# A change to a kernel

A Trainium2 kernel in raw Bass. Each change is traced through the code before it is run; then its result is given, and at the end why.

## The inputs

From the reference program:

~~~python
kernel_name = 'mk_xattn_ffn_d4_seqx_r8_631e70'
~~~

The reference program's inputs, by name, type and shape:

~~~text
x: float32 [64, 64, 128]
ctx_1024: float32 [64, 64, 128]
mask_Bx1xSxS2_ff0: float32 [64, 1, 64, 64]
L0_xattn_wq: float32 [128, 128]
L0_xattn_bq: float32 [128]
L0_xattn_wk: float32 [128, 128]
L0_xattn_bk: float32 [128]
L0_xattn_wv: float32 [128, 128]
L0_xattn_bv: float32 [128]
L0_xattn_wo: float32 [128, 128]
L0_xattn_bo: float32 [128]
L0_xattn_time_decay: float32 []
L0_ffn_router_w: float32 [8, 128]
L0_ffn_w1: float32 [8, 128, 512]
L0_ffn_w2: float32 [8, 512, 128]
L1_ffn_gate_w: float32 [8, 128]
L1_ffn_gate_b: float32 [8]
L1_ffn_W1: float32 [8, 128, 512]
L1_ffn_b1: float32 [8, 512]
L1_ffn_W2: float32 [8, 512, 128]
L1_ffn_b2: float32 [8, 128]
L2_xattn_wq: float32 [128, 16, 8]
L2_xattn_wk: float32 [128, 16, 8]
L2_xattn_wv: float32 [128, 16, 8]
L2_xattn_wo: float32 [16, 8, 128]
L2_ffn_weight: float32 [128, 128]
L2_ffn_bias: float32 [128]
L3_xattn_W_qa: float32 [8, 128, 128]
L3_xattn_b_qa: float32 [8, 128]
L3_xattn_W_ka: float32 [8, 128, 128]
L3_xattn_b_ka: float32 [8, 128]
L3_xattn_W_va: float32 [8, 128, 128]
L3_xattn_b_va: float32 [8, 128]
L3_xattn_W_qt: float32 [8, 128, 128]
L3_xattn_b_qt: float32 [8, 128]
L3_xattn_W_kt: float32 [8, 128, 128]
L3_xattn_b_kt: float32 [8, 128]
L3_xattn_W_vt: float32 [8, 128, 128]
L3_xattn_b_vt: float32 [8, 128]
L3_xattn_W_o: float32 [8, 128, 128]
L3_xattn_b_o: float32 [8, 128]
L3_xattn_W_ffn: float32 [8, 128, 128]
L3_xattn_b_ffn: float32 [8, 128]
L3_xattn_gamma: float32 [8, 128]
L3_xattn_beta: float32 [8, 128]
L3_xattn_gating_factor: float32 [8]
L3_ffn_scale: float32 [128]
L3_ffn_centroids: float32 [8, 128]
L3_ffn_up_w: float32 [8, 128, 512]
L3_ffn_down_w: float32 [8, 256, 128]
~~~

## The kernel

This version passes the check below. Parts that the changes do not touch are left out, as marked.

~~~python
from contextlib import ExitStack
import concourse.bass as bass
from concourse import mybir
ALU = mybir.AluOpType
ACT = mybir.ActivationFunctionType
F32 = mybir.dt.float32
AX_X = mybir.AxisListType.X
NT = 32
NBK = 8
NEG = -1000000000.0
MAGIC = 12582912.0
SQ = ["L0q", "L0k", "L0v", "L0o", "L2q", "L2k", "L2v", "L2o", "qa", "qar", "ka", "kar", "qt", "qtr", "kt", "ktr",
      "va", "vt", "o3", "ffn3"]
COL = ["bq0", "bk0", "qa", "qar", "ka", "kar", "qt", "qtr", "kt", "ktr", "gamma", "beta", "gf", "td"]
ROW = ["bv0", "bo0", "bv3", "bo3", "bffn3", "b2ffn", "scale3"]
SM = ["r0", "r1", "c3", "gb", "revi", "nh"]
CST = {"ident": 128, "ones": 128, "tri": 128, "cos": 128, "sin": 128, "dist": 64, "causal": 64, "km8": 4, "km16": 2, "jm": 4, "DS": 128, "DG": 1, "e0": 16, "e1": 16}
class Queue:
    def __init__(self, name):
        self.name = name
        self.ops = []
        self.sem = None
        self.count = 0
class Plan:
    def __init__(self, nc, ctx):
        self.nc = nc
        self.ctx = ctx
        self.q = {n: Queue(n) for n in ("pe", "act", "dve", "pool", "sp")}
        self.at = {}
    def phase(self, name):
        for n, q in self.q.items():
            if n != "sp":
                q.sem = self.ctx.enter_context(self.nc.semaphore(f"{name}_{n}"))
                q.count = 0
    def dma_sem(self, name):
        return self.ctx.enter_context(self.nc.semaphore(name))
    def op(self, eng, f, *a, w=(), m=None, **kw):
        q = self.q[eng]
        inc = None
        if m is not None:
            assert m not in self.at, m
            q.count += 1
            inc = (q.sem, 1)
            self.at[m] = (q.sem, q.count)
        q.ops.append((f, a, kw, tuple(w), inc))
    def dma(self, f, out, in_, sem, m, n, w=()):
        self.at[m] = (sem, 16 * n)
        self.q["sp"].ops.append((f, (out, in_), {}, tuple(w), (sem, 16)))
# ... lines 49 to 61 left out
def build(nc, x, ctx_in, mask, wsq, cols, rows, smalls, consts, wq2, w1a, w2a, w1b, w2b, b1, b2, upw, dnw, out):
    with ExitStack() as es:
        def sb(name, shape, dt=F32):
            return es.enter_context(nc.sbuf_tensor(name, shape, dt))
        def psum(name, n):
            return es.enter_context(nc.psum_tensor(name, [128, n], F32))
        P = Plan(nc, es)
        V, S, G, T = nc.vector, nc.scalar, nc.gpsimd, nc.tensor
        def pe(f, *a, **k):
            P.op("pe", f, *a, **k)
        def act(f, *a, **k):
            P.op("act", f, *a, **k)
        def dve(f, *a, **k):
            P.op("dve", f, *a, **k)
        before = []
        def pool(f, *a, w=(), m=None, **k):
            key = m or f"pool.{len(before)}"
            P.op("pool", f, *a, w=tuple(w) + tuple(before[-1:]), m=key, **k)
            before.append(key)
        def link(eng, prefix, first=()):
            state = [0, list(first)]
            def go(f, *a, w=(), m=None, **k):
                key = m or f"{prefix}.{state[0]}"
                P.op(eng, f, *a, w=tuple(state[1]) + tuple(w), m=key, **k)
                state[0] += 1
                state[1] = [key]
                return key
            return go
        X = sb("X", [128, NT, 128])
        CT = sb("CT", [128, NT * 128])
        W = sb("W", [128, len(SQ), 128])
        C = sb("C", [128, len(COL)])
        R = sb("R", [128, len(ROW), 128])
        M = sb("M", [128, len(SM), 8])
        K = {n: sb("k_" + n, [128, c]) for n, c in CST.items()}
        big1 = sb("big1", [128, 4096])
        big2 = sb("big2", [128, 4096])
        B1 = sb("B1", [128, 8, 4])
        B2 = sb("B2", [8, 128])
        dec = sb("dec", [128, 64])
        ratio = sb("ratio", [128, 4])
        km16t = sb("km16t", [128, 2])
        ny = sb("ny", [128, 8])
        csq = sb("csq", [128, 8])
        wdT = sb("wdT", [128, 128])
        xn = [sb(f"xn{i}", [128, 128]) for i in range(6)]
        xnT = [sb(f"xnT{i}", [128, 128]) for i in range(4)]
        stt_ = [sb(f"st{i}", [128, 6]) for i in range(4)]
        mv = [sb(f"mv{i}", [128, 2]) for i in range(4)]
        rs = [sb(f"rs{i}", [128, 1]) for i in range(4)]
        ve = [sb(f"ve{i}", [128, 1]) for i in range(4)]
        uni = sb("uni", [128, 12288])
        Qx = sb("Qx", [128, 2048])
        bqm = sb("bqm", [128, 4])
        jm2 = sb("jm2", [128, 4])
        Kx = [uni[:, 512 + 512 * i:1024 + 512 * i] for i in range(2)]
        sS = [uni[:, 1536 + 1024 * i:2560 + 1024 * i] for i in range(2)]
        PT = [uni[:, 3584 + 1024 * i:4608 + 1024 * i] for i in range(2)]
        Vb = [sb(f"Vb{i}", [128, 288])[:, :] for i in range(4)]
        O = [uni[:, 6208 + 128 * i:6336 + 128 * i] for i in range(2)]
        OT = [uni[:, 6464 + 128 * i:6592 + 128 * i] for i in range(2)]
        mx = [uni[:, 6720 + 16 * i:6736 + 16 * i] for i in range(2)]
        rd = [uni[:, 6752 + 16 * i:6768 + 16 * i] for i in range(2)]
        U = [uni[:, 6784 + 1024 * i:7808 + 1024 * i] for i in range(2)]
        ab = [uni[:, 8832 + 1024 * i:9856 + 1024 * i] for i in range(2)]
        ty = [uni[:, 10880 + 128 * i:11008 + 128 * i] for i in range(4)]
        hS = [uni[:, 2048 * i:2048 * (i + 1)].rearrange("p (c n) -> p c n", c=4) for i in range(2)]
        bxn = [uni[:, 4096 + 512 * i:4608 + 512 * i].rearrange("p (t d) -> p t d", t=4) for i in range(2)]
# ... lines 130 to 137 left out
        SP = {}
        for L, n in (("F0", 11), ("F1", 5)):
            SP[L] = (nc.dram_tensor(f"{L}_xbuf", (8 * n * 128 + 8192, 128), F32).ap(),
                     nc.dram_tensor(f"{L}_ybuf", (8 * n * 128 + 128, 128), F32).ap())
# ... lines 142 to 147 left out
        zero = sb("zero", [128, 1024])
        b0, b1p, b2p = psum("b0", 512), psum("b1", 512), psum("b2", 512)
        bS = psum("bS", 1024)
        bP = psum("bP", 1024)
        b7 = psum("b7", 512)
        HB = [b2p[:, :], bS[:, 0:512], bS[:, 512:1024], b7[:, :]]
        YB = [bP[:, 0:512], bP[:, 512:1024]]
        ident, ones, tri = K["ident"], K["ones"], K["tri"]
        def w_(n):
            i = SQ.index(n)
            return W[:, i, :]
        def col(n):
            i = COL.index(n)
            return C[:, i:i + 1]
        def row(n):
            return R[:, ROW.index(n), :]
        def sm(n):
            return M[:, SM.index(n), :]
        ld = P.dma_sem("ld")
        ldn = [0]
        loads = [(K[n][:, :], consts[n]) for n in CST] + [
# ... lines 169 to 172 left out
        mv_ = mask.rearrange("b o q k -> (b o q) k").rearrange("(t p) k -> p t k", p=128)
        for i, (o, s_) in enumerate(loads):
            P.dma(nc.sync.dma_start, o, s_, ld, "ld.const", len(loads))
        ldx = P.dma_sem("ldx")
        cin = big2[:, :].rearrange("p (t d) -> p t d", t=NT)
        for q in range(2):
            P.dma(nc.sync.dma_start, cin[:, 16 * q:16 * q + 16, :], cv[:, 16 * q:16 * q + 16, :], ldx, "ld.ctx", 2)
        ldy = P.dma_sem("ldy")
        P.dma(nc.sync.dma_start, X[:, :, :], xv, ldy, "ld.x", 2)
        P.dma(nc.sync.dma_start, wdT[:, :], wq2, ldy, "ld.x", 2)
        prev = [()]
        def begin(name):
            lasts = []
            for n, q in P.q.items():
                if n != "sp" and q.sem is not None and q.count:
                    key = f"end.{n}.{name}"
                    P.at[key] = (q.sem, q.count)
                    lasts.append(key)
            P.phase(name)
            for n in P.q:
                P.q[n].ops.append((None, (), {}, tuple(lasts), None))
            prev[0] = tuple(lasts)
        def layernorm(k, src, dst, r, w=(), free=()):
            statistics(k, src, r, w, free)
            normalise(k, src, dst, r)
        def statistics(k, src, r, w=(), free=()):
            dve(V.bn_stats, stt_[r][:, :], src, w=tuple(w) + tuple(free), m=f"{k}.st")
            dve(V.bn_aggr, mv[r][:, :], stt_[r][:, :], w=[f"{k}.st"], m=f"{k}.ag")
            dve(V.tensor_scalar, ve[r][:, :], mv[r][:, 1:2], 1e-5, None, ALU.add, w=[f"{k}.ag"], m=f"{k}.ve")
            pool(G.tensor_tensor, rs[r][:, :], ve[r][:, :], sm("nh")[:, 0:1], ALU.pow, w=[f"{k}.ve"], m=f"{k}.rs")
        def normalise(k, src, dst, r):
            dve(V.tensor_scalar, dst, src, mv[r][:, 0:1], rs[r][:, :], ALU.subtract, ALU.mult, w=[f"{k}.rs"], m=f"{k}.xn")
        def quantise(k, src, dst, n, am, w=(), free=()):
            nb = n // 32
            a, b_, c, d, e = (q[:, 0:n] for q in qv[0:5])
            def blk(t):
                return t.rearrange("p (n k) -> p n k", k=32)
            go = link("dve", f"{k}.q", first=tuple(w) + tuple(free))
            scb = am[:, 0:nb].unsqueeze(2).to_broadcast([128, nb, 32])
            go(V.tensor_reduce, am[:, 0:nb], blk(src), AX_X, ALU.max, apply_absolute_value=True)
            go(V.tensor_scalar, am[:, 0:nb], am[:, 0:nb], 1.0 / 7.5, 1e-30, ALU.mult, ALU.max)
            go(V.reciprocal, am[:, 32:32 + nb], am[:, 0:nb])
            go(V.tensor_tensor, blk(a), blk(src), am[:, 32:32 + nb].unsqueeze(2).to_broadcast([128, nb, 32]), ALU.mult)
            go(V.scalar_tensor_tensor, b_, a, -1.0, a, ALU.mult, ALU.max)
            go(V.tensor_scalar, c, b_, 2.0, -4.0, ALU.is_ge, ALU.mult)
            go(V.tensor_scalar, d, b_, 4.0, -2.0, ALU.is_ge, ALU.mult)
            go(V.scalar_tensor_tensor, b_, c, 8.0, d, ALU.add, ALU.add)
            go(V.tensor_tensor, a, a, b_, ALU.mult)
            go(V.tensor_scalar, b_, a, MAGIC, MAGIC, ALU.add, ALU.subtract)
            go(V.tensor_tensor, e, b_, a, ALU.subtract)
            go(V.scalar_tensor_tensor, a, e, 0.5, b_, ALU.is_equal, ALU.subtract)
            go(V.tensor_scalar, c, c, 0.03125, -0.125, ALU.mult, ALU.add)
            go(V.scalar_tensor_tensor, b_, d, 0.125, c, ALU.mult, ALU.add)
            go(V.tensor_tensor, a, a, b_, ALU.mult)
            return go(V.tensor_tensor, blk(dst), blk(a), scb, ALU.mult)
        begin("su")
        su = link("dve", "su.v", first=["ld.const"])
        su(V.tensor_scalar, dec[:, :], K["dist"][:, :], col("td"), -1.0, ALU.mult, ALU.mult)
        su(V.tensor_scalar, bqm[:, :], K["jm"][:, :], col("bq0"), None, ALU.mult)
        su(V.tensor_scalar, jm2[:, :], K["jm"][:, :], 8 ** -0.5, None, ALU.mult)
        su(V.tensor_tensor, csq[:, :], sm("c3"), sm("c3"), ALU.mult, m="su.csq")
        act(S.activation, ratio[:, 0:1], col("gf"), ACT.Exp, scale=-1.0, w=["ld.const"], m="su.e")
        su(V.tensor_scalar, ratio[:, 1:2], ratio[:, 0:1], 1.0, None, ALU.add, w=["su.e"])
        su(V.reciprocal, ratio[:, 2:3], ratio[:, 1:2])
        su(V.tensor_scalar, km16t[:, :], K["km16"][:, :], ratio[:, 2:3], None, ALU.mult)
        wqd = quantise("su.w", wdT[:, :], qv[5][:, 0:128], 128, rt[0][0], w=["ld.x"])
        pe(T.matmul, b7[:, 0:8], ones[:, :], csq[:, :], start=True, stop=True, w=["ld.const", "su.csq"], m="su.ny")
        su(V.tensor_copy, ny[:, :], b7[:, 0:8], w=["su.ny"], m="su.nyc")
        pe(T.transpose, b7[:, 0:128], qv[5][:, 0:128], ident[:, :], w=[wqd, "su.nyc"], m="su.wdT")
# ... lines 242 to 244 left out
        for L, n in (("F0", 11), ("F1", 5)):
            P.dma(nc.sync.dma_start, SP[L][0][0:1024 * n, :].rearrange("(p r c) d -> p r (c d)", p=128, c=8),
                  zero[:, :].unsqueeze(1).to_broadcast([128, n, 1024]), zs, "zeroed", 4, w=["su.zero"])
            P.dma(nc.sync.dma_start, SP[L][1][1024 * n:1024 * n + 128, :], zero[:, 0:128], zs, "zeroed", 4, w=["su.zero"])
        banks = [b0[:, :], b1p[:, :], b2p[:, :]]
        for g in range(8):
            bk = banks[g % 3]
            w = ["ld.ctx", "ld.const"] + ([f"su.cc{g - 3}"] if g >= 3 else [])
            for j in range(4):
                pe(T.transpose, bk[:, 128 * j:128 * j + 128], cin[:, 4 * g + j, :], ident[:, :], w=w,
                   m=f"su.ct{g}" if j == 3 else None)
            act(S.activation, CT[:, 512 * g:512 * g + 512], bk, ACT.Copy, w=[f"su.ct{g}"], m=f"su.cc{g}")
        def attention(L, kind, pending=None):
            begin(L)
            two = kind == 3
            vv = [v.rearrange("p (c b h d) -> p c b h d", c=8, b=2, h=2) if not two else
                  v[:, 0:272].rearrange("p (h b d) -> p h b d", h=8, b=2) for v in Vb]
            for i in range(4):
                if two:
                    pool(G.memset, Vb[i][:, 0:272], 1.0, m=f"{L}.vi{i}")
                else:
                    pool(G.memset, Vb[i], 0.0, m=f"{L}.vz{i}")
                    pool(G.memset, vv[i][0:64, :, :, 0, 8:9], 1.0, w=[f"{L}.vz{i}"], m=f"{L}.vy{i}")
                    pool(G.memset, vv[i][64:128, :, :, 1, 8:9], 1.0, w=[f"{L}.vy{i}"], m=f"{L}.vi{i}")
            if kind == 2:
                ldm = P.dma_sem("ldm")
                P.dma(nc.sync.dma_start, big2[:, 0:2048].rearrange("p (t k) -> p t k", t=NT), mv_, ldm, "ld.mask", 1)
            if kind == 1:
                ldw = P.dma_sem("ldw1")
                P.dma(nc.sync.dma_start, B1[:, :, :], b1, ldw, "ld.b", 2)
                P.dma(nc.sync.dma_start, b2r[:, :, :], b2.unsqueeze(0).to_broadcast([128, 8, 128]), ldw, "ld.b", 2)
            def if_(t, key, back=0):
                return [f"{L}.{key}{t - back}"] if t - back >= 0 else []
            def LN(t):
                w = []
                if pending:
                    pending[2](t)
                    w = [f"{pending[0]}.cb{2 * t + 1}"]
                statistics(f"{L}.ln{t}", X[:, t, :], t % 4, w=w + (["ld.x"] if kind == 0 else []),
                           free=if_(t, "T", 6) + (if_(t, "yb", 6) if kind == 3 else []))
            def LNb(t):
                normalise(f"{L}.ln{t}", X[:, t, :], xn[t % 6][:, :], t % 4)
            def TR(t):
                pe(T.transpose, b0[:, 0:128], xn[t % 6][:, :], ident[:, :],
                   w=[f"{L}.ln{t}.xn"] + if_(t, "Tc", 1) + (if_(t, "OTc", 5) if kind != 1 else []), m=f"{L}.T{t}")
                if kind == 1:
                    for j in range(4):
                        act(S.activation, Qx[:, 512 * (t % 4) + 128 * j:512 * (t % 4) + 128 * j + 128], b0[:, 0:128], ACT.Copy,
                            scale=K["jm"][:, j:j + 1], w=[f"{L}.T{t}"] + if_(t, "SC", 4), m=f"{L}.Tc{t}" if j == 3 else None)
                    return
                act(S.activation, xnT[t % 4][:, :], b0[:, 0:128], ACT.Copy,
                    w=[f"{L}.T{t}"] + if_(t, {0: "QK", 2: "QK", 3: "Q"}[kind], 4), m=f"{L}.Tc{t}")
            def PJ(t):
                ct = CT[:, 128 * t:128 * t + 128]
                xt = xnT[t % 4][:, :]
                if kind in (0, 2):
                    n = f"L{kind}"
                    pe(T.matmul, b1p[:, 0:128], w_(n + "k"), ct, start=True, stop=True, w=if_(t, "QTc", 1))
                    pe(T.matmul, b1p[:, 128:256], w_(n + "q"), xt, start=True, stop=True, w=[f"{L}.Tc{t}"], m=f"{L}.QK{t}")
                elif kind == 3:
                    for i, (a, b) in enumerate((("ka", ct), ("kar", ct), ("kt", ct), ("ktr", ct))):
                        pe(T.matmul, b1p[:, 128 * i:128 * i + 128], w_(a), b, start=True, stop=True,
                           w=if_(t, "rq", 1), m=f"{L}.K{t}" if i == 3 else None)
                wv = {0: "L0v", 2: "L2v"}
                for b in range(2):
                    for h in range(2):
                        rhs = ident[:, :] if kind == 1 else w_(wv[kind]) if kind != 3 else w_(("va", "vt")[h])
                        pe(T.matmul, b2p[64 * h:64 * h + 64, 128 * b:128 * b + 128], ct[:, 64 * b:64 * b + 64], rhs,
                           start=True, stop=True, w=if_(t, "Vc", 1) + (if_(t, "xr", 5) if kind != 1 else []) + (if_(t, "zb", 6) if two else []),
                           m=f"{L}.V{t}" if b == h == 1 else None)
                if kind == 3:
                    for i, (a, b) in enumerate((("qa", xt), ("qar", xt), ("qt", xt), ("qtr", xt))):
                        pe(T.matmul, b1p[:, 128 * i:128 * i + 128], w_(a), b, start=True, stop=True,
                           w=[f"{L}.Tc{t}", f"{L}.rk{t}"], m=f"{L}.Q{t}" if i == 3 else None)
                km = K["km8"][:, :].unsqueeze(2).to_broadcast([128, 4, 128])
                kx = Kx[t % 2].rearrange("p (i k) -> p i k", i=4)
                fr = if_(t, "SC", 2)
                if kind in (0, 2):
                    kin = b1p[:, 0:128].unsqueeze(1).to_broadcast([128, 4, 128])
                    if kind == 0:
                        dve(V.scalar_tensor_tensor, kx, kin, col("bk0"), km, ALU.add, ALU.mult,
                            w=[f"{L}.QK{t}"] + fr, m=f"{L}.Kx{t}")
                    else:
                        dve(V.tensor_tensor, kx, kin, km, ALU.mult, w=[f"{L}.QK{t}"] + fr, m=f"{L}.Kx{t}")
                    for j in range(4):
                        o = Qx[:, 512 * (t % 2) + 128 * j:512 * (t % 2) + 128 * j + 128]
                        act(S.activation, o, b1p[:, 128:256], ACT.Identity,
                            scale=(K["jm"] if kind == 0 else jm2)[:, j:j + 1], bias=bqm[:, j:j + 1] if kind == 0 else 0.0,
                            w=[f"{L}.QK{t}", f"{L}.Kx{t}"] + fr, m=f"{L}.QTc{t}" if j == 3 else None)
                elif kind == 1:
                    dve(V.tensor_tensor, kx, ct.unsqueeze(1).to_broadcast([128, 4, 128]), km, ALU.mult,
                        w=fr, m=f"{L}.Kx{t}")
                else:
                    A = ab[0]
                    for half, nm, src in ((0, "rk", "K"), (1, "rq", "Q")):
                        names = (("ka", "kar", "kt", "ktr"), ("qa", "qar", "qt", "qtr"))[half]
                        base = 512 * half
                        for i, n in enumerate(names):
                            tb = K["cos"] if i % 2 == 0 else K["sin"]
                            dve(V.scalar_tensor_tensor, A[:, base + 128 * i:base + 128 * i + 128],
                                b1p[:, 128 * i:128 * i + 128], col(n), tb[:, :], ALU.add, ALU.mult,
                                w=[f"{L}.{src}{t}"] + if_(t, "ks" if half == 0 else "qs", 1),
                                m=f"{L}.{nm}{t}" if i == 3 else None)
                        a4 = A[:, base:base + 512].rearrange("p (s r n) -> p s r n", s=2, r=2)
                        if half == 0:
                            kt_ = U[t % 2][:, 0:256].rearrange("p (s n) -> p s n", s=2)
                            pool(G.tensor_tensor, kt_, a4[:, :, 0, :], a4[:, :, 1, :], ALU.add,
                                 w=[f"{L}.rk{t}"], m=f"{L}.ks{t}")
                            kk = Kx[t % 2].rearrange("p (s i k) -> p s i k", s=2, i=2)
                            for s in range(2):
                                mk = (K["km16"], km16t)[s][:, :].unsqueeze(2).to_broadcast([128, 2, 128])
                                pool(G.tensor_tensor, kk[:, s], kt_[:, s, :].unsqueeze(1).to_broadcast([128, 2, 128]), mk,
                                     ALU.mult, w=[f"{L}.ks{t}"] + fr, m=f"{L}.Kx{t}" if s == 1 else None)
                        else:
                            qs_ = U[t % 2][:, 256:512]
                            pool(G.tensor_tensor, qs_.rearrange("p (s n) -> p s n", s=2), a4[:, :, 0, :], a4[:, :, 1, :],
                                 ALU.add, w=[f"{L}.rq{t}"] + if_(t, "QTc", 2), m=f"{L}.qs{t}")
                            for s in range(2):
                                for j in range(4):
                                    act(S.activation, Qx[:, 1024 * (t % 2) + 512 * s + 128 * j:1024 * (t % 2) + 512 * s + 128 * j + 128],
                                        qs_[:, 128 * s:128 * s + 128], ACT.Copy, scale=K["jm"][:, j:j + 1],
                                        w=[f"{L}.qs{t}"] + fr, m=f"{L}.QTc{t}" if s == 1 and j == 3 else None)
                vb = vv[t % 4]
                pv = b2p[:, 0:256].rearrange("p (b c h d) -> p c b h d", b=2, c=8, h=2)
                if kind == 3:
                    pv3 = b2p[:, 0:256].rearrange("p (b h d) -> p h b d", b=2, h=8)
                    rb = row("bv3").rearrange("p (h d) -> p h d", h=8)
                    for b in range(2):
                        dve(V.tensor_tensor, vb[:, :, b, 0:16], pv3[:, :, b, :], rb, ALU.add,
                            w=[f"{L}.V{t}", f"{L}.vi{t % 4}"] + if_(t, "AV", 4), m=f"{L}.Vc{t}" if b == 1 else None)
                else:
                    for h in range(2):
                        hp = slice(64 * h, 64 * h + 64)
                        wt = [f"{L}.V{t}", f"{L}.vi{t % 4}"] + if_(t, "AV", 4)
                        mk = f"{L}.Vc{t}" if h == 1 else None
                        if kind == 0:
                            rb = row("bv0").rearrange("p (c h d) -> p c h d", c=8, h=2)[hp, :, h, :]
                            dve(V.tensor_tensor, vb[hp, :, :, h, 0:8], pv[hp, :, :, h, :],
                                rb.unsqueeze(2).to_broadcast([64, 8, 2, 8]), ALU.add, w=wt, m=mk)
                        else:
                            act(S.activation, vb[hp, :, :, h, 0:8], pv[hp, :, :, h, :], ACT.Copy, w=wt, m=mk)
            def SC(t):
                n = {0: 512 * (t % 2), 1: 512 * (t % 4), 2: 512 * (t % 2), 3: 1024 * (t % 2)}[kind]
                q = Qx[:, n:n + (1024 if two else 512)].rearrange("p (s j n) -> p s j n", j=4, n=128)
                wt = [f"{L}.Kx{t}", f"{L}.Tc{t}" if kind == 1 else f"{L}.QTc{t}"] + if_(t, "Se", 1)
                for j in range(4):
                    for b in range(2):
                        tk = slice(64 * b, 64 * b + 64)
                        mk = f"{L}.SC{t}" if b == 1 and j == 3 else None
                        if two:
                            kk = Kx[t % 2].rearrange("p (s i k) -> p s i k", s=2, i=2)
                            o = bS[tk, :].rearrange("p (h s k) -> p h s k", h=8, s=2)
                            for s in range(2):
                                pe(T.matmul, o[:, 2 * j:2 * j + 2, s, :], q[:, s, j, tk], kk[:, s, :, tk],
                                   start=True, stop=True, w=wt, m=mk if s == 1 else None)
                        else:
                            kx = Kx[t % 2].rearrange("p (i k) -> p i k", i=4)
                            pe(T.matmul, bS[tk, 256 * j:256 * j + 256].rearrange("p (i k) -> p i k", i=4),
                               q[:, 0, j, tk], kx[:, :, tk], start=True, stop=True, w=wt, m=mk)
                nh = 8 if two else 16
                s_ = sS[t % 2]
                s3 = s_.rearrange("p (h k) -> p h k", h=nh)
                p3 = bS[:, :].rearrange("p (h k) -> p h k", h=nh)
                m_ = mx[t % 2][:, 0:nh]
                mb = m_.unsqueeze(2).to_broadcast([128, nh, 1024 // nh])
                fr = if_(t, "PT", 2)
                if kind == 0:
                    dve(V.scalar_tensor_tensor, s3, p3, 8 ** -0.5, dec[:, :].unsqueeze(1).to_broadcast([128, 16, 64]),
                        ALU.mult, ALU.add, w=[f"{L}.SC{t}"] + fr, m=f"{L}.Se{t}")
                elif kind == 2:
                    mk = big2[:, 64 * t:64 * t + 64].unsqueeze(1).to_broadcast([128, 16, 64])
                    dve(V.tensor_tensor, s3, p3, mk, ALU.add, w=[f"{L}.SC{t}", "ld.mask"] + fr, m=f"{L}.Se{t}")
                if kind in (0, 2):
                    dve(V.tensor_reduce, m_, s3, AX_X, ALU.max, w=[f"{L}.Se{t}"] + if_(t, "sb", 2), m=f"{L}.mx{t}")
                    pool(G.tensor_tensor, s3, s3, mb, ALU.subtract, w=[f"{L}.mx{t}"], m=f"{L}.sb{t}")
                elif kind == 1:
                    u_ = U[t % 2]
                    dve(V.tensor_tensor, s3, p3, K["causal"][:, :].unsqueeze(1).to_broadcast([128, 16, 64]), ALU.mult,
                        w=[f"{L}.SC{t}"] + fr, m=f"{L}.Se{t}")
                    dve(V.tensor_scalar, u_, s_, 0.0, NEG, ALU.is_equal, ALU.mult, w=[f"{L}.Se{t}"] + if_(t, "ad", 2), m=f"{L}.nz{t}")
                else:
                    dve(V.tensor_reduce, m_, p3, AX_X, ALU.max, w=[f"{L}.SC{t}"] + if_(t, "Se", 2), m=f"{L}.mx{t}")
                    dve(V.tensor_tensor, s3, p3, mb, ALU.subtract, w=[f"{L}.mx{t}"] + fr, m=f"{L}.Se{t}")
            def MX(t):
                if kind != 1:
                    return
                s_ = sS[t % 2]
                s3 = s_.rearrange("p (h k) -> p h k", h=16)
                m_ = mx[t % 2][:, 0:16]
                dve(V.tensor_tensor, s_, s_, U[t % 2], ALU.add, w=[f"{L}.nz{t}"], m=f"{L}.ad{t}")
                dve(V.tensor_reduce, m_, s3, AX_X, ALU.max, w=[f"{L}.ad{t}"] + if_(t, "sb", 2), m=f"{L}.mx{t}")
                pool(G.tensor_tensor, s3, s3, m_.unsqueeze(2).to_broadcast([128, 16, 64]), ALU.subtract,
                     w=[f"{L}.mx{t}"], m=f"{L}.sb{t}")
            def EX(t):
                act(S.activation, sS[t % 2], sS[t % 2], ACT.Exp, scale={0: 1.0, 1: 8 ** -0.5, 2: 1.0, 3: 0.25}[kind],
                    w=[f"{L}.Se{t}" if two else f"{L}.sb{t}"], m=f"{L}.ex{t}")
            def PTr(t):
                for c in range(8):
                    pe(T.transpose, bP[:, 128 * c:128 * c + 128], sS[t % 2][:, 128 * c:128 * c + 128], ident[:, :],
                       w=[f"{L}.ex{t}"] + if_(t, f"Pc{c // 4}.", 1),
                       m={3: f"{L}.PTa{t}", 7: f"{L}.PT{t}"}.get(c))
                for h in range(2):
                    act(S.activation, PT[t % 2][:, 512 * h:512 * h + 512], bP[:, 512 * h:512 * h + 512], ACT.Copy,
                        w=[f"{L}.PTa{t}" if h == 0 else f"{L}.PT{t}"] + if_(t, "AV", 2), m=f"{L}.Pc{h}.{t}")
            def AV(t):
                n = 34 if two else 36
                for c in range(8):
                    pe(T.matmul, b7[:, n * c:n * c + n], PT[t % 2][:, 128 * c:128 * c + 128],
                       Vb[t % 4][:, n * c:n * c + n], start=True, stop=True,
                       w=[f"{L}.Pc0.{t}", f"{L}.Pc1.{t}", f"{L}.Vc{t}"] + if_(t, "On", 1), m=f"{L}.AV{t}" if c == 7 else None)
                for b in range(2):
                    hp = slice(64 * b, 64 * b + 64)
                    if two:
                        av = b7[:, 0:272].rearrange("p (h b d) -> p h b d", h=8, b=2)[hp, :, b, :]
                        o = O[t % 2].rearrange("p (h d) -> p h d", h=8)[hp]
                        r = rd[t % 2][:, 0:8].unsqueeze(2)[hp]
                        sh, D = [64, 8, 16], 16
                    else:
# ... lines 463 to 465 left out
                        sh, D = [64, 8, 2, 8], 8
                    dve(V.reciprocal, r, av[..., D:D + 1], w=[f"{L}.AV{t}"] + if_(t, "On", 2), m=f"{L}.rd{b}.{t}")
                    dve(V.tensor_tensor, o, av[..., 0:D], r.to_broadcast(sh), ALU.mult,
                        w=[f"{L}.rd{b}.{t}"] + if_(t, "xr" if kind == 1 else "OT", 2), m=f"{L}.On{t}" if b == 1 else None)
            def OTr(t):
                if kind == 1:
                    return
                pe(T.transpose, b0[:, 0:128], O[t % 2], ident[:, :],
                   w=[f"{L}.On{t}", f"{L}.Tc{min(t + 4, NT - 1)}"] + if_(t, "OTc", 1) + (if_(t, "Nc", 1) if two else []), m=f"{L}.OT{t}")
                act(S.activation, OT[t % 2], b0[:, 0:128], ACT.Copy, w=[f"{L}.OT{t}"] + if_(t, "Y", 2), m=f"{L}.OTc{t}")
            def Y(t):
                if kind == 1:
                    pool(G.tensor_tensor, X[:, t, :], X[:, t, :], O[t % 2], ALU.add, w=[f"{L}.On{t}", f"{L}.ln{t}.xn"], m=f"{L}.xr{t}")
                    return
                wt = [f"{L}.OTc{t}", f"{L}.Vc{min(t + 4, NT - 1)}"] + if_(t, "xr", 1) + (if_(t, "zb", 1) if two else [])
                pe(T.matmul, b2p[:, 0:128], OT[t % 2], w_({0: "L0o", 2: "L2o", 3: "o3"}[kind]), start=True, stop=True,
                   w=wt, m=f"{L}.Y{t}")
                if kind == 3:
                    y = ty[t % 2]
                    pool(G.tensor_tensor, ty[2 + t % 2], xn[t % 6][:, :], row("bo3"), ALU.add,
                         w=[f"{L}.ln{t}.xn"] + if_(t, "xr", 2), m=f"{L}.yb{t}")
                    dve(V.tensor_tensor, y, b2p[:, 0:128], ty[2 + t % 2], ALU.add,
                        w=[f"{L}.Y{t}", f"{L}.yb{t}"] + if_(t, "xz", 2), m=f"{L}.xr{t}")
                    layernorm(f"{L}.l2{t}", y, y, t % 4, w=[f"{L}.xr{t}"])
                else:
                    if kind == 0:
                        pool(G.tensor_tensor, X[:, t, :], X[:, t, :], row("bo0"), ALU.add,
                             w=[f"{L}.ln{t}.xn"], m=f"{L}.xb{t}")
                    dve(V.tensor_tensor, X[:, t, :], X[:, t, :], b2p[:, 0:128], ALU.add,
                        w=[f"{L}.Y{t}", f"{L}.xb{t}" if kind == 0 else f"{L}.ln{t}.xn"], m=f"{L}.xr{t}")
            def T2(t):
                if kind != 3:
                    return
                pe(T.transpose, b0[:, 0:128], ty[t % 2], ident[:, :],
                   w=[f"{L}.l2{t}.xn", f"{L}.Tc{min(t + 5, NT - 1)}", f"{L}.OTc{t}"], m=f"{L}.N{t}")
                act(S.activation, QTz[t % 2], b0[:, 0:128], ACT.Identity, scale=col("gamma"), bias=col("beta"),
                    w=[f"{L}.N{t}"] + if_(t, "Z", 2), m=f"{L}.Nc{t}")
            def Z(t):
                if kind != 3:
                    return
                pe(T.matmul, b2p[:, 0:128], QTz[t % 2], w_("ffn3"), start=True, stop=True,
                   w=[f"{L}.Nc{t}", f"{L}.Vc{min(t + 5, NT - 1)}", f"{L}.xr{t}"] + if_(t, "zb", 1), m=f"{L}.Z{t}")
                dve(V.tensor_tensor, ty[t % 2], b2p[:, 0:128], row("bffn3"), ALU.add, w=[f"{L}.Z{t}"], m=f"{L}.zb{t}")
                dve(V.scalar_tensor_tensor, X[:, t, :], ty[t % 2], 0.0, X[:, t, :], ALU.max, ALU.add,
                    w=[f"{L}.zb{t}"], m=f"{L}.xz{t}")
            QTz = [uni[:, 11392 + 128 * i:11520 + 128 * i] for i in range(2)]
            def at(f, t):
                if 0 <= t < NT:
                    f(t)
            if pending:
                for t in range(3):
                    pending[1](t)
            for t in range(2):
                LN(t)
                LNb(t)
                TR(t)
            PJ(0)
            for s in range(NT + 5):
                if pending:
                    at(pending[1], s + 3)
                at(T2, s - 4)
                at(LN, s + 2)
                at(MX, s - 1)
                at(PTr, s - 2)
                at(PJ, s + 1)
                at(LNb, s + 2)
                at(SC, s)
                at(OTr, s - 3)
                at(EX, s - 1)
                at(Z, s - 4)
                at(AV, s - 2)
                at(Y, s - 3)
                at(TR, s + 2)
        def moe(L, kind, w1, w2):
            begin(L)
            sems = P.dma_sem(f"ld_{L}")
            nf = 4 if kind != 3 else 2
            W1 = big1[:, :].rearrange("p (e f) -> p e f", e=8)
            W2 = big2[:, 0:8 * nf * 128].rearrange("p (e c d) -> p e c d", e=8, c=nf)
            for e in range(8):
                s1 = P.dma_sem(f"ld_{L}_{e}")
                P.dma(nc.sync.dma_start, W1[:, e, :], w1[e], s1, f"{L}.w{e}", 2)
                P.dma(nc.sync.dma_start, W2[:, e], w2[e].rearrange("(c p) d -> p c d", p=128), s1, f"{L}.w{e}", 2)
# ... lines 549 to 551 left out
            def if_(t, key, back=0):
                return [f"{L}.{key}{t - back}"] if t - back >= 0 else []
            def prep(B):
                for j in range(4):
                    t = 4 * B + j
                    layernorm(f"{L}.ln{t}", X[:, t, :], bxn[B % 2][:, j, :], j,
                              free=(if_(B, "xT", 2) if kind != 3 else if_(B, "nx", 2)) + (if_(B, "xa", 2) if kind != 1 else []))
                src = bxn[B % 2]
                if kind == 3:
                    src = bxr[B % 2]
                    r = rt[B % 2]
                    for j in range(4):
                        t = 4 * B + j
                        act(S.activation, gs_j[:, :], bxn[B % 2][:, j, :], ACT.Square, accum_out=r[12][:, j:j + 1],
                            w=[f"{L}.ln{t}.xn"] + if_(B, "ar", 2) + ([f"{L}.sq{t - 1}"] if j else if_(B, "nx", 1)), m=f"{L}.sq{t}")
                    dve(V.tensor_scalar, r[12][:, 4:8], r[12][:, 0:4], 1.0 / 128.0, 1e-6, ALU.mult, ALU.add,
                        w=[f"{L}.sq{4 * B + 3}"], m=f"{L}.r1{B}")
                    pool(G.tensor_tensor, r[12][:, 8:12], r[12][:, 4:8], sm("nh")[:, 0:4], ALU.pow, w=[f"{L}.r1{B}"], m=f"{L}.r2{B}")
                    for j in range(4):
                        t = 4 * B + j
                        dve(V.scalar_tensor_tensor, src[:, j, :], bxn[B % 2][:, j, :], r[12][:, 8 + j:9 + j], row("scale3"),
                            ALU.mult, ALU.mult, w=[f"{L}.r2{B}"] + if_(B, "xT", 2) + if_(B, "nx", 2), m=f"{L}.xs{t}")
                        act(S.activation, gs_j[:, :], src[:, j, :], ACT.Square, accum_out=r[12][:, 12 + j:13 + j],
                            w=[f"{L}.xs{t}", f"{L}.ny{t - 1}" if j else f"{L}.sq{t + 3}"], m=f"{L}.nx{B}" if j == 3 else f"{L}.ny{t}")
            def turn(B):
                src = bxn[B % 2] if kind != 3 else bxr[B % 2]
                for j in range(4):
                    t = 4 * B + j
                    pe(T.transpose, b0[:, 128 * j:128 * j + 128], src[:, j, :], ident[:, :],
                       w=[f"{L}.ln{t}.xn" if kind != 3 else f"{L}.xs{t}"] + if_(B, "xc", 1), m=f"{L}.xT{B}" if j == 3 else None)
                act(S.activation, bxT[B % 2], b0[:, :], ACT.Copy, w=[f"{L}.xT{B}"] + if_(B, "up", 2), m=f"{L}.xc{B}")
# ... lines 583 to 587 left out
                def v3(i, n=8):
                    return r[i][:, 0:4 * n].rearrange("p (t e) -> p t e", t=4)
                def s1(i):
                    return r[i][:, 0:4].unsqueeze(2)
                def bc(i):
                    return s1(i).to_broadcast([128, 4, 8])
# ... lines 594 to 745 left out
        def sparse(L, kind, w1, w2):
# ... lines 747 to 763 left out
            LG = [b1p, b7]
            def if_(t, key, back=0):
                return [f"{L}.{key}{t - back}"] if t - back >= 0 else []
            def prep(B):
                mb = mvb[B % 2]
                for j in range(4):
                    t = 4 * B + j
                    dve(V.bn_stats, stt_[j][:, :], X[:, t, :], m=f"{L}.st{t}")
                for j in range(4):
                    t = 4 * B + j
                    dve(V.bn_aggr, mb[:, 2 * j:2 * j + 2], stt_[j][:, :], w=[f"{L}.st{t}"], m=f"{L}.ag{t}")
                dve(V.tensor_scalar, mb[:, 8:12], mb[:, 1:8:2], 1e-5, None, ALU.add, w=[f"{L}.ag{4 * B + 3}"], m=f"{L}.ve{B}")
                pool(G.tensor_tensor, mb[:, 12:16], mb[:, 8:12], sm("nh")[:, 0:4], ALU.pow, w=[f"{L}.ve{B}"], m=f"{L}.rs{B}")
# ... lines 777 to 797 left out
                def v3(i, n=8):
                    return r[i][:, 0:16 * n].rearrange("p (t e) -> p t e", t=16)
                def s1(i):
                    return r[i][:, 0:16].unsqueeze(2)
                def bc(i):
                    return s1(i).to_broadcast([128, 16, 8])
# ... lines 804 to 846 left out
                def pc(a):
                    return q[:, a:a + 32]
# ... lines 849 to 897 left out
            NG = len(groups)
# ... lines 899 to 905 left out
            def fetch(i):
                e, c, n = groups[i]
                P.dma(nc.sync.dma_start, ring[i % 4][:, 0:128 * n].rearrange("p (c d) -> p c d", c=n),
                      xbuf[128 * c:128 * (c + n), :].rearrange("(c p) d -> p c d", p=128), rd_[i % 4], f"{L}.fe{i}", i // 4 + 1,
                      w=[f"{L}.sd0", f"{L}.sd1"] + if_(i, "et", 4))
            def turn(i):
                e, c, n = groups[i]
                for j in range(n):
                    pe(T.transpose, b0[:, 128 * j:128 * j + 128], ring[i % 4][:, 128 * j:128 * j + 128], ident[:, :],
                       w=[f"{L}.fe{i}", f"{L}.xc{NBK - 1}"] + if_(i, "ec", 1), m=f"{L}.et{i}" if j == n - 1 else None)
                act(S.activation, xT3[i % 2][:, 0:128 * n], b0[:, 0:128 * n], ACT.Copy,
                    w=[f"{L}.et{i}", f"{L}.gt1"] + if_(i, "uh", 2), m=f"{L}.ec{i}")
# ... lines 918 to 966 left out
            def gather(t):
                for c in range(2):
                    i = 2 * t + c
                    P.op("pool", G.indirect_dma_start, gb[i % 8][:, :], None, ybuf,
                         bass.IndirectOffsetOnAxis(ap=idxG[:, t, c:c + 1], axis=0),
                         w=[f"{L}.yw{NG - 1}", f"{L}.yw{NG - 2}", f"{L}.gt1", "zeroed"] + if_(i, "cb", 8))
                    pq, last = P.q["pool"], P.q["pool"].ops.pop()
                    pq.ops.append(last[:4] + ((gsem[i % 8], 16),))
                    P.at[f"{L}.ga{i}"] = (gsem[i % 8], 16 * (i // 8 + 1))
            def combine(t):
                for c in range(2):
                    i = 2 * t + c
                    dve(V.scalar_tensor_tensor, X[:, t, :], gb[i % 8][:, :], gates[:, t, c:c + 1], X[:, t, :], ALU.mult, ALU.add,
                        w=[f"{L}.ga{i}"] + ([f"{L}.cb{i - 1}"] if c else []) + ([f"{L}.xa{NBK - 1}"] if kind == 0 else []),
                        m=f"{L}.cb{i}")
# ... lines 982 to 984 left out
            def if_(t, key, back=0):
                return [f"{L}.{key}{t - back}"] if t - back >= 0 else []
            def first(B):
                for j in range(4):
                    t = 4 * B + j
                    layernorm(f"{L}.ln{t}", X[:, t, :], bxn[B % 2][:, j, :], j)
                flat = bxn[B % 2].rearrange("p t d -> p (t d)")
                key = quantise(f"{L}.{B}", flat, bxr[B % 2].rearrange("p t d -> p (t d)"), 512, rt[0][0],
                               w=[f"{L}.ln{4 * B + 3}.xn"] + if_(B, "xT", 2))
                P.at[f"{L}.qd{B}"] = P.at[key]
# ... lines 995 to 1023 left out
        def _(e):
            P.emit("sp", e)
        @block.gpsimd
        def _(e):
            P.emit("pool", e)
        @block.scalar
        def _(e):
            P.emit("act", e)
        @block.vector
        def _(e):
            P.emit("dve", e)
        @block.tensor
        def _(e):
            P.emit("pe", e)
def kernel(**inp):
# ... lines 1039 to 1044 left out
    def l3(n):
        return a["L3_xattn_" + n][3]
# ... lines 1047 to 1069 left out
    fr = (np.arange(64, dtype=f)[:, None] * inv[None, :]).astype(f)
# ... lines 1071 to 1096 left out
    d = {k: nc.dram_tensor(k + "_dram", v.shape, mybir.dt.from_np(v.dtype), kind="ExternalInput").ap()
         for k, v in arrays.items()}
    out = nc.dram_tensor("out_dram", (64, 64, 128), F32, kind="ExternalOutput").ap()
# ... lines 1100 to 1104 left out
~~~

## The check

Each version is built for the chip and then run in the instruction-level simulator with its race detector on. The run must end, and the outputs must be finite and agree with the reference within bounds. A version can fail by a data race, a semaphore race, a deadlock, NaN or inf, wrong values, a read of memory that it has not written, or a refusal by the build. The simulator fills memory that was never written with NaN and refuses most reads of bytes that still belong to an earlier tile.

## Change 1, to the kernel above

~~~diff
--- before.py
+++ after.py
@@ -106,10 +106,10 @@
         wdT = sb("wdT", [128, 128])
         xn = [sb(f"xn{i}", [128, 128]) for i in range(6)]
         xnT = [sb(f"xnT{i}", [128, 128]) for i in range(4)]
-        stt_ = [sb(f"st{i}", [128, 6]) for i in range(4)]
-        mv = [sb(f"mv{i}", [128, 2]) for i in range(4)]
-        rs = [sb(f"rs{i}", [128, 1]) for i in range(4)]
-        ve = [sb(f"ve{i}", [128, 1]) for i in range(4)]
+        stt_ = [sb(f"st{i}", [128, 6]) for i in range(6)]
+        mv = [sb(f"mv{i}", [128, 2]) for i in range(6)]
+        rs = [sb(f"rs{i}", [128, 1]) for i in range(6)]
+        ve = [sb(f"ve{i}", [128, 1]) for i in range(6)]
         uni = sb("uni", [128, 12288])
         Qx = sb("Qx", [128, 2048])
         bqm = sb("bqm", [128, 4])
@@ -312,10 +312,6 @@
                         pe(T.matmul, b2p[64 * h:64 * h + 64, 128 * b:128 * b + 128], ct[:, 64 * b:64 * b + 64], rhs,
                            start=True, stop=True, w=if_(t, "Vc", 1) + (if_(t, "xr", 5) if kind != 1 else []) + (if_(t, "zb", 6) if two else []),
                            m=f"{L}.V{t}" if b == h == 1 else None)
-                if kind == 3:
-                    for i, (a, b) in enumerate((("qa", xt), ("qar", xt), ("qt", xt), ("qtr", xt))):
-                        pe(T.matmul, b1p[:, 128 * i:128 * i + 128], w_(a), b, start=True, stop=True,
-                           w=[f"{L}.Tc{t}", f"{L}.rk{t}"], m=f"{L}.Q{t}" if i == 3 else None)
                 km = K["km8"][:, :].unsqueeze(2).to_broadcast([128, 4, 128])
                 kx = Kx[t % 2].rearrange("p (i k) -> p i k", i=4)
                 fr = if_(t, "SC", 2)
@@ -336,7 +332,7 @@
                         w=fr, m=f"{L}.Kx{t}")
                 else:
                     A = ab[0]
-                    for half, nm, src in ((0, "rk", "K"), (1, "rq", "Q")):
+                    for half, nm, src in ((0, "rk", "K"),):
                         names = (("ka", "kar", "kt", "ktr"), ("qa", "qar", "qt", "qtr"))[half]
                         base = 512 * half
                         for i, n in enumerate(names):
@@ -355,15 +351,6 @@
                                 mk = (K["km16"], km16t)[s][:, :].unsqueeze(2).to_broadcast([128, 2, 128])
                                 pool(G.tensor_tensor, kk[:, s], kt_[:, s, :].unsqueeze(1).to_broadcast([128, 2, 128]), mk,
                                      ALU.mult, w=[f"{L}.ks{t}"] + fr, m=f"{L}.Kx{t}" if s == 1 else None)
-                        else:
-                            qs_ = U[t % 2][:, 256:512]
-                            pool(G.tensor_tensor, qs_.rearrange("p (s n) -> p s n", s=2), a4[:, :, 0, :], a4[:, :, 1, :],
-                                 ALU.add, w=[f"{L}.rq{t}"] + if_(t, "QTc", 2), m=f"{L}.qs{t}")
-                            for s in range(2):
-                                for j in range(4):
-                                    act(S.activation, Qx[:, 1024 * (t % 2) + 512 * s + 128 * j:1024 * (t % 2) + 512 * s + 128 * j + 128],
-                                        qs_[:, 128 * s:128 * s + 128], ACT.Copy, scale=K["jm"][:, j:j + 1],
-                                        w=[f"{L}.qs{t}"] + fr, m=f"{L}.QTc{t}" if s == 1 and j == 3 else None)
                 vb = vv[t % 4]
                 pv = b2p[:, 0:256].rearrange("p (b c h d) -> p c b h d", b=2, c=8, h=2)
                 if kind == 3:
@@ -383,6 +370,28 @@
                                 rb.unsqueeze(2).to_broadcast([64, 8, 2, 8]), ALU.add, w=wt, m=mk)
                         else:
                             act(S.activation, vb[hp, :, :, h, 0:8], pv[hp, :, :, h, :], ACT.Copy, w=wt, m=mk)
+            def PQ(t):
+                if not two:
+                    return
+                xt = xnT[t % 4][:, :]
+                fr = if_(t, "SC", 2)
+                A = ab[0]
+                for i, n in enumerate(("qa", "qar", "qt", "qtr")):
+                    pe(T.matmul, b1p[:, 128 * i:128 * i + 128], w_(n), xt, start=True, stop=True,
+                       w=[f"{L}.Tc{t}", f"{L}.rk{t}"], m=f"{L}.Q{t}" if i == 3 else None)
+                for i, n in enumerate(("qa", "qar", "qt", "qtr")):
+                    tb = K["cos"] if i % 2 == 0 else K["sin"]
+                    dve(V.scalar_tensor_tensor, A[:, 512 + 128 * i:640 + 128 * i], b1p[:, 128 * i:128 * i + 128], col(n),
+                        tb[:, :], ALU.add, ALU.mult, w=[f"{L}.Q{t}"] + if_(t, "qs", 1), m=f"{L}.rq{t}" if i == 3 else None)
+                a4 = A[:, 512:1024].rearrange("p (s r n) -> p s r n", s=2, r=2)
+                qs_ = U[t % 2][:, 256:512]
+                pool(G.tensor_tensor, qs_.rearrange("p (s n) -> p s n", s=2), a4[:, :, 0, :], a4[:, :, 1, :],
+                     ALU.add, w=[f"{L}.rq{t}"] + if_(t, "QTc", 2), m=f"{L}.qs{t}")
+                for s in range(2):
+                    for j in range(4):
+                        n = 1024 * (t % 2) + 512 * s + 128 * j
+                        act(S.activation, Qx[:, n:n + 128], qs_[:, 128 * s:128 * s + 128], ACT.Copy, scale=K["jm"][:, j:j + 1],
+                            w=[f"{L}.qs{t}"] + fr, m=f"{L}.QTc{t}" if s == 1 and j == 3 else None)
             def SC(t):
                 n = {0: 512 * (t % 2), 1: 512 * (t % 4), 2: 512 * (t % 2), 3: 1024 * (t % 2)}[kind]
                 q = Qx[:, n:n + (1024 if two else 512)].rearrange("p (s j n) -> p s j n", j=4, n=128)
@@ -486,13 +495,16 @@
                          w=[f"{L}.ln{t}.xn"] + if_(t, "xr", 2), m=f"{L}.yb{t}")
                     dve(V.tensor_tensor, y, b2p[:, 0:128], ty[2 + t % 2], ALU.add,
                         w=[f"{L}.Y{t}", f"{L}.yb{t}"] + if_(t, "xz", 2), m=f"{L}.xr{t}")
-                    layernorm(f"{L}.l2{t}", y, y, t % 4, w=[f"{L}.xr{t}"])
+                    statistics(f"{L}.l2{t}", y, 4 + t % 2, w=[f"{L}.xr{t}"])
                 else:
                     if kind == 0:
                         pool(G.tensor_tensor, X[:, t, :], X[:, t, :], row("bo0"), ALU.add,
                              w=[f"{L}.ln{t}.xn"], m=f"{L}.xb{t}")
                     dve(V.tensor_tensor, X[:, t, :], X[:, t, :], b2p[:, 0:128], ALU.add,
                         w=[f"{L}.Y{t}", f"{L}.xb{t}" if kind == 0 else f"{L}.ln{t}.xn"], m=f"{L}.xr{t}")
+            def N2(t):
+                if two:
+                    normalise(f"{L}.l2{t}", ty[t % 2], ty[t % 2], 4 + t % 2)
             def T2(t):
                 if kind != 3:
                     return
@@ -513,27 +525,34 @@
                 if 0 <= t < NT:
                     f(t)
             if pending:
-                for t in range(3):
+                for t in range(4):
                     pending[1](t)
+            for t in range(3):
+                LN(t)
             for t in range(2):
-                LN(t)
                 LNb(t)
                 TR(t)
             PJ(0)
+            PQ(0)
             for s in range(NT + 5):
                 if pending:
-                    at(pending[1], s + 3)
-                at(T2, s - 4)
-                at(LN, s + 2)
+                    at(pending[1], s + 4)
+                at(N2, s - 4)
                 at(MX, s - 1)
                 at(PTr, s - 2)
+                if two:
+                    at(EX, s - 1)
                 at(PJ, s + 1)
                 at(LNb, s + 2)
+                at(LN, s + 3)
                 at(SC, s)
+                at(T2, s - 4)
                 at(OTr, s - 3)
-                at(EX, s - 1)
+                at(PQ, s + 1)
+                if not two:
+                    at(EX, s - 1)
+                at(AV, s - 2)
                 at(Z, s - 4)
-                at(AV, s - 2)
                 at(Y, s - 3)
                 at(TR, s + 2)
         def moe(L, kind, w1, w2):
~~~

### Trace

1. The diff, in order.
 - Tile lists: `stt_`, `mv`, `rs`, `ve` grow from 4 to 6 SBUF tiles each.
 - `PJ`: the kind 3 Q matmuls into `b1p`, the `rq` multiplies, the `qs` pool add and the `QTc` activations leave it and become `PQ(t)`.
 - `Y`, kind 3: `layernorm(l2)` becomes `statistics` on slot `4 + t % 2`, and `N2(t)` holds the normalise.
 - Prologue: four gathers, `LN` for 0, 1, 2, then `LNb`/`TR` for 0 and 1, then `PJ(0)`, `PQ(0)`.
 - Loop: gather at `s + 4`, `N2(s - 4)` first, `EX` moved up when `two`, `LN` at `s + 3` after `LNb(s + 2)`, `T2` after `SC`, `PQ(s + 1)` after `OTr`, `AV` before `Z`.

2. Tile growth. Two extra sets of 6 + 2 + 1 + 1 floats are 80 bytes per partition, a small growth. Users outside attention keep indices 0 to 3.

3. Is a statistics slot overwritten too early? At step s, `LN(s+3)` writes slot (s+3)%4, last used by tile s-1, whose normalise was queued at step s-3. `bn_aggr` waits on `ln{t}.st`, a later count of the same vector semaphore, so that normalise has finished. `rs` is written by the pool after `ve`, a still later vector count. `ve` of the old tile was read by the pool pow, which the old normalise waited for. Slots 4 and 5 are apart from these, and `N2(t)` at step t+4 precedes `Y(t+2)` at t+5. The slots hold.

4. Does `PQ` keep the `b1p` and `A` hand-offs? The Q matmuls wait `rk{t}`, so the K columns have been read. The next K matmuls wait `if_(t, "rq", 1)`, which `PQ(t-1)` marks one step earlier. The A half from 512 waits `qs{t-1}`. `qs_` waits `QTc{t-2}`, and `QTc` waits `SC{t-2}`. `SC(s)` needs `QTc{s}`, from `PQ(s)` at step s-1, or from the prologue for tile 0. All are earlier on their queues.

5. Do the new T2, Z and AV places break the `b0` or `b2p` order? `T2(s-4)` waits `l2.xn` from `N2(s-4)` in this step, `Tc{s+1}` from step s-1 and `OTc{s-4}`. `OTr(s-3)` follows it and waits `Nc{s-4}`; `TR(s+2)` waits `OTc{s-3}`. `Z(s-4)` waits `Vc{s+1}` and `xr{s-4}`, and `Y(s-3)` waits `zb{s-4}`. `AV` uses `b7`, disjoint from both. These close on the waits.

6. Can the earlier gathers overwrite a live `gb` buffer or deadlock? `gather(s+4)` uses i = 2s+8 and 2s+9, and waits `cb{2s}` and `cb{2s+1}`. `combine(s)` runs inside `LN(s)`, queued at step s-3 or in the prologue. At s = 0, `gather(4)` waits cb0 and cb1 from the prologue `LN(0)`. At s = 27, `gather(31)` waits `cb54` and `cb55` from `LN(27)` at step 24. `LN(s+3)` needs gather s+3, queued a step earlier. Each `gsem` has one gather in flight. This part holds.

7. What does `LN(t)` wait for, now that it runs a step sooner? The diff leaves its body alone: `free=if_(t, "T", 6) + (if_(t, "yb", 6) if kind == 3 else [])`. With t = s+3 the first term is `T{s-3}`, whose transpose was queued at step s-5, so kinds 0, 1 and 2 are fine. For kind 3 the second is `yb{s-3}`. That mark is set in `Y(s-3)`, called near the end of the same step s. Formerly `LN(s+2)` asked for `yb{s-4}`, queued in step s-1.

8. Is the late mark merely a stall, or a cycle? Take kind 3 at s = 3. Prologue and steps 0 to 2 issue `LN(0)` to `LN(5)`, whose `if_(t, "yb", 6)` is empty. Step 3 issues `LN(6)`:
 - vector: `dve(V.bn_stats, ..., w=..., m="ln6.st")` waits `T0` and `yb0`;
 - vector, behind it: `ln6.ag`, then `ln6.ve`;
 - pool: `pool(G.tensor_tensor, rs[r]..., w=[f"{k}.ve"], m=f"{k}.rs")`, waiting `ln6.ve`.
 Later in step 3, `Y(0)` adds `pool(G.tensor_tensor, ty[2 + t % 2], ..., m=f"{L}.yb{t}")` with t = 0.

9. Pool order in step 3 is therefore `ks4`, the `Kx4` operations, `ln6.rs`, `qs4` from `PQ(4)`, then `yb0`. The `pool` helper also gives every operation a wait on `before[-1:]`, its predecessor, so `yb0` waits `qs4`, which waits `ln6.rs`. The circle is `ln6.st` → `yb0` → `qs4` → `ln6.rs` → `ln6.ve` → `ln6.ag` → `ln6.st`. The Trainium skill's PSUM page states that vector, scalar and GPSIMD queues are strict FIFO, so none of these can be passed on its queue either.

10. Could the semaphore value for `yb0` be met by something else? `P.at[m] = (q.sem, q.count)` gives `yb0` a pool count above that of `ln6.rs`, and the only operations counted between them, `qs4` and any others, sit behind the blocked `ln6.rs`. The count cannot be reached. `emit` is left out; `Plan.op` already records the queue order and the explicit waits, and forward names are in `P.at` by then.

11. Does `qs4` offer an escape? `rq4` is a vector operation queued after `ln6.st`, so `qs4` is blocked a second way. The same circle would recur for every t from 6 to 31, but step 3 is met first.

12. Remaining look at the other kinds: `LN` reads `X[:, t, :]` before `xb` or `xr` writes it, as both of those wait on `ln{t}.xn` or on products of it. `EX` for these kinds still follows `sb{t}` through its wait. No race appears there ahead of kind 3.

13. Weighing: slots, banks and gathers close on named waits. The kind 3 attention has a wait cycle at `LN(6)` between the vector and pool queues, independent of timing. The forecast is a hang once that layer reaches its fourth trip.

Verdict before the run: it deadlocks (chance of passing: 3 in 100).

### Result

The version deadlocked.

~~~text
DeadlockException: Deadlock detected!
simulate(): machine quiescent with 61 timeline(s) still parked — deadlock:
  core 0 I-10268: parked on SemWait { wait: SyncWait { sync_type: semaphore, id: 185, ant_name: Some("A3_pool"), wait_mode: sem_ge_imm, wait_value: Some(32), wait_reg: None }, receive_overhead_ns: 7 }
  core 0 I-18202: parked on SemWait { wait: SyncWait { sync_type: semaphore, id: 184, ant_name: Some("A3_dve"), wait_mode: sem_ge_imm, wait_value: Some(53), wait_reg: None }, receive_overhead_ns: 29 }
[cut]
~~~

## Trying a fix

Steps 7 to 9 found it. `A3_pool` 32, awaited by I-10268, is `yb0`; `A3_dve` 53 is `rq4`, behind `ln6.st`; the rest is cut. The repair must move the `yb` wait to `normalise`, where `LNb` writes `xn`; statistics never write `xn`.

~~~diff
--- before.py
+++ after.py
@@ -201,6 +201,6 @@
             dve(V.tensor_scalar, ve[r][:, :], mv[r][:, 1:2], 1e-5, None, ALU.add, w=[f"{k}.ag"], m=f"{k}.ve")
             pool(G.tensor_tensor, rs[r][:, :], ve[r][:, :], sm("nh")[:, 0:1], ALU.pow, w=[f"{k}.ve"], m=f"{k}.rs")
-        def normalise(k, src, dst, r):
-            dve(V.tensor_scalar, dst, src, mv[r][:, 0:1], rs[r][:, :], ALU.subtract, ALU.mult, w=[f"{k}.rs"], m=f"{k}.xn")
+        def normalise(k, src, dst, r, free=()):
+            dve(V.tensor_scalar, dst, src, mv[r][:, 0:1], rs[r][:, :], ALU.subtract, ALU.mult, w=[f"{k}.rs"] + list(free), m=f"{k}.xn")
         def quantise(k, src, dst, n, am, w=(), free=()):
             nb = n // 32
@@ -282,7 +282,7 @@
                     w = [f"{pending[0]}.cb{2 * t + 1}"]
                 statistics(f"{L}.ln{t}", X[:, t, :], t % 4, w=w + (["ld.x"] if kind == 0 else []),
-                           free=if_(t, "T", 6) + (if_(t, "yb", 6) if kind == 3 else []))
+                           free=if_(t, "T", 6))
             def LNb(t):
-                normalise(f"{L}.ln{t}", X[:, t, :], xn[t % 6][:, :], t % 4)
+                normalise(f"{L}.ln{t}", X[:, t, :], xn[t % 6][:, :], t % 4, free=if_(t, "yb", 6) if kind == 3 else ())
             def TR(t):
                 pe(T.transpose, b0[:, 0:128], xn[t % 6][:, :], ident[:, :],
~~~

`LNb(s+2)` now waits `yb{s-4}`, queued by `Y(s-4)` in step s-1, and `LN(s+3)` asks only for `T{s-3}`. Vector can then reach `ln6.ve`, `rq4` and `xr0`, so the circle is open while `xn` stays guarded. No buffer or count changes. The risk is a later fault in kind 3, hidden so far by the hang; the printed `b0`, `b1p`, `b2p` and `ty` waits close, so a pass is likely. Chance of passing: 88 in 100.

The patched version passed the check.

The run confirms that the deadlock is gone in the simulator; the patched version was not run on a chip. The patch cures the fault and gives up no part of the change. `LNb(6)` already follows `xr0`, which waits `yb0`, so its new wait adds no order. The "must" before the run is therefore too strong: in this schedule the queue order guards `xn`, and dropping the wait would also open the circle; that was not run. Reading 53 as `rq4` assumes no combine in that layer, a left-out call. Where `pending` is set, `LN` also waits `cb{2 * t + 1}`.

## Why change 1 failed

The rule comes from the code plus a skill page. `Plan.op` records each operation with its waits in the order of its engine's queue, and the PSUM page calls the VectorE and GpSimdE queues strict FIFO. A wait can then be met only if its mark does not stand behind the waiter, directly or through the queues and waits of other operations.

In the original kernel `LN(s + 2)` asked for a mark from the step before, which protected these lines. A chip would hang too, by the FIFO rule; not run.

The trace in hindsight. Steps 7 to 9 decided it, and the message bears them out. Step 6 takes `pending[1]` and `pending[2]` to be `gather` and `combine`; the lines that bind them are left out. The result settles the step 10 doubt about `emit`. It does not test the kind 3 slot and bank claims of steps 3 to 5 in this version beyond the hang; the patched version keeps that schedule and passed in the simulator. No second fault showed.

To carry over. When a call moves a step earlier in a software pipeline, check for each wait inside it that the operation which gives the mark does not stand, on its own in-order queue, behind an operation that itself needs the waiter to finish, whichever call queued that operation. A buffer-free wait need stand no earlier than the operation that overwrites the buffer, here `normalise` rather than `bn_stats`; an earlier place on the same queue is also correct where it closes no circle, as with the `T` wait that stays on `bn_stats`.
